# A change to a kernel

A Trainium2 kernel in raw Bass. Each change is traced through the code before it is run; then its result is given, and at the end why.

## The inputs

The reference program's inputs, by name, type and shape:

~~~text
x: float32 [32, 256, 28, 28]
L0_conv_alpha_a1: float32 [1]
L0_conv_beta_a1: float32 [1]
L0_conv_w1: float32 [256, 256, 3, 3]
L0_conv_g1: float32 [256]
L0_conv_b1: float32 [256]
L0_conv_pos1: float32 [256]
L0_conv_neg1: float32 [256]
L0_conv_alpha_a2: float32 [1]
L0_conv_beta_a2: float32 [1]
L0_conv_w2: float32 [256, 256, 3, 3]
L0_conv_g2: float32 [256]
L0_conv_b2: float32 [256]
L0_conv_pos2: float32 [256]
L0_conv_neg2: float32 [256]
~~~

## The kernel

This version passes the check below. Parts that the changes do not touch are left out, as marked.

~~~python
import concourse.bass as bass
from concourse import mybir
from concourse.alu_op_type import AluOpType as ALU
from contextlib import ExitStack
IMAGES, CHANNELS, SIDE = 32, 256, 28
PIX = SIDE * SIDE
HALVES = CHANNELS // 128
PAD = SIDE + 2
TAPS = 9
ROWS = SIDE // 2
TILE = ROWS * SIDE
KINDS = 4
QUAD = 4
QUADS = IMAGES // QUAD
GROUPS = KINDS * HALVES
FAN = CHANNELS * TAPS
IMG = HALVES * PIX
SBOX = (ROWS + 2) * PAD
EPS = 1e-5
PARTS = 3
VALS = 1 + TAPS
WEIGHT_LOADS = 2
LAG = 3
G, B, POS, NEG = 0, 2, 4, 6
PER_LAYER = 8
ALPHA, BETA = 16, 18
PARAMS = 20
C_SEL, C_PLACE, C_ID, C_MASK, C_LO, CONSTS = 0, 1024, 2048, 2176, 2176 + TILE, 2176 + TILE + 2
def binary_resnet_block(nc, x, w1, w2, params, consts, out):
    fp32, bf16, i16 = mybir.dt.float32, mybir.dt.bfloat16, mybir.dt.int16
    ACT = mybir.ActivationFunctionType
    AX = mybir.AxisListType
    ds = bass.ds
    ctx = ExitStack()
    with ctx:
        def sb(name, shape, dt):
            return ctx.enter_context(nc.sbuf_tensor(name, shape, dt))
        def pb(name, shape, dt):
            return ctx.enter_context(nc.psum_tensor(name, shape, dt))
        def sem(name):
            return ctx.enter_context(nc.semaphore(name))
# ... lines 42 to 45 left out
        V = sb("V", [128, 2, HALVES, 2, 2 * ROWS * PAD], bf16)
        M = sb("M", [128, 2, KINDS, HALVES, TILE], i16)
# ... lines 48 to 74 left out
        D = sb("D", [128, HALVES, 128], bf16)
        DT = sb("DT", [128, CHANNELS], bf16)
# ... lines 77 to 81 left out
        def col(n):
            cursor[0] += n
            return small[:, cursor[0] - n:cursor[0]]
        nbeta = col(2)
        alpha = col(2)
# ... lines 87 to 106 left out
        SCR = (IMAGES - 14) * IMG
# ... lines 108 to 148 left out
        placed_dve = sem("placed_dve")
        q_ready = sem("q_ready")
        halves_added = sem("halves_added")
        v_ready = sem("v_ready")
        group_done = sem("group_done")
        pair_copied = sem("pair_copied")
        mid_ready = sem("mid_ready")
        conv_ready = sem("conv_ready")
        half_ready = sem("half_ready")
        chan_done = sem("chan_done")
        chan_all = sem("chan_all")
        chan_copied = sem("chan_copied")
        pool_step = sem("pool_step")
        box_ready = sem("box_ready")
        stat_term = sem("stat_term")
        stat_used = sem("stat_used")
        squared = sem("squared")
        fin_term = sem("fin_term")
        fin_used = sem("fin_used")
        layer_ready = sem("layer_ready")
        straight_ready = sem("straight_ready")
        relu_ready = sem("relu_ready")
        out_ready = sem("out_ready")
        x1_dram = nc.dram_tensor("x1_dram", (IMAGES, CHANNELS, PIX), fp32).ap()
        def dram_image(a, n):
            return a[ds(n, 1), :, :].rearrange("o (h p) n -> p (o h) n", p=128)
        def transformed(j, m, h):
            a = V[:, j % 2, h, 0 if m in (0, 3) else 1, :]
            if m in (0, 3):
                return a.rearrange("p (t two c) -> p t two c", two=2, c=PAD)[:, :, m // 3, :]
            return a.rearrange("p (m t c) -> p m t c", m=2, c=PAD)[:, m - 1, :, :]
        def conv_image(n, o=None):
            if o is None:
                return conv[:, ds(n * IMG, IMG)]
            return conv[:, ds(n * IMG + o * PIX, PIX)]
        PLACE_ORDER = [0, 2, 1, 3]
        PLACED_ACT = [0, 4, 7, 11]
        def first_image(k):
            return k // 2 if k % 2 == 0 else IMAGES - QUAD + k // 2
        FIRST_ENDS = 5
        OPENING_SUMS = {(0, 5): 0, (1, 3): 1, (1, 5): 2, (2, 1): 3, (2, 7): 4, (3, 3): 5}
        def first_bank(c):
            return (prod[:, 0:2, :], prod[:, 2:4, :], term, prod[:, 2:4, :], term)[c]
        def stats_at(g, first, last, j, k, layer=0):
            def place(back):
                return (g - 1, j + QUAD - back) if j < back else (g, j - back)
            found = []
            if last and j == 3:
                slots = {1: (2, 0), 2: (2, 1), 5: (1, 0), 6: (1, 1)}
            elif last and j == 2:
                slots = {1: (3, 0), 2: (3, 1), 5: (2, 0), 6: (2, 1)}
            elif first and j < LAG:
                slots = {}
            elif first and layer == 1:
                slots = {5: (LAG, 0), 7: (LAG, 1)}
            else:
                slots = {2: (LAG, 0), 6: (LAG, 1)}
            if k in slots:
                back, o = slots[k]
                found.append((*place(back), o))
            return found
        def stats_before(g, first, last, j):
            return 2 * (QUAD * g + j - LAG)
        block = ctx.enter_context(nc.Block())
        @block.sync
        def _(sp):
            def load_weights(w, o):
                for c in range(WEIGHT_LOADS):
                    part = slice(c * FAN // WEIGHT_LOADS, (c + 1) * FAN // WEIGHT_LOADS)
                    sp.dma_start(wraw[:, o, part], w[o * 128:(o + 1) * 128, part]).then_inc(w_loaded[o][c], 16)
            for o in range(HALVES):
                load_weights(w1, o)
            sp.dma_start(cst[:, :], consts.bitcast(bf16)).then_inc(const_loaded, 16)
            for j in range(QUAD):
                sp.dma_start(xs[:, j, :, :], dram_image(x, j)).then_inc(x_loaded[j], 16)
# ... lines 224 to 226 left out
            with sp.Fori(1, QUADS) as g:
                for j in range(QUAD):
                    sp.wait_ge(q_ready, 2 * (QUAD * g + j) - 6)
                    sp.dma_start(xs[:, j, :, :], dram_image(x, QUAD * g + j)).then_inc(x_loaded[j], 16)
            sp.wait_ge(conv_ready, IMAGES - 1)
# ... lines 232 to 236 left out
            def store_output(g, k, image):
                sp.wait_ge(out_ready, 2 * (8 * g + k + 1))
                sp.dma_start(dram_image(out, image), ring[k]).then_inc(out_stored[k], 16)
# ... lines 240 to 247 left out
        def _(pe):
            def turn_weights(layer, k):
# ... lines 250 to 254 left out
                if layer == 0:
                    bank = prod[:, k % 4, :]
                    if k >= 4:
                        pe.wait_ge((wturn_act, wturn_dve)[k % 2], (k - 4) // 2 + 1)
                else:
                    bank = spare[:, :]
                    if k:
# ... lines 262 to 267 left out
                            wtr[:, o, m, kw * CHANNELS + h * 128:kw * CHANNELS + h * 128 + 128], ident)
                last.then_inc(wturn_done, 1)
            def turn_rows(nth):
                pe.wait_ge(rows_ready, nth + 1)
                if nth == 1:
                    pe.wait_ge(wturn_act, 8)
                    pe.wait_ge(wturn_dve, 8)
                elif nth:
                    pe.wait_ge(rows_copied, nth)
                if nth == 3:
                    pe.wait_ge(placed_act, PLACED_ACT[nth])
                for o in range(HALVES):
                    last = nc.tensor.transpose(spare[:, :].bitcast(bf16)[:, o * 128:(o + 1) * 128], D[:, o, :], ident)
                last.then_inc(rows_turned, 1)
            def place_rows(nth, k, bank):
                if k == 0:
                    pe.wait_ge(rows_copied, nth + 1)
                for i in range(2):
                    rj = 2 * k + i
                    last = nc.tensor.matmul(bank[:, 256 * i:256 * i + 256],
                                            cst[:, C_PLACE + 128 * rj:C_PLACE + 128 * rj + 128], DT[:, :],
                                            start=True, stop=True)
                last.then_inc(placed, 1)
            def place_beside(nth, k):
                if k == 0:
                    turn_rows(nth)
                elif k <= 4:
                    if k > 1:
                        pe.wait_ge(placed_act, PLACED_ACT[nth] + k - 1)
                    place_rows(nth, k - 1, spare[:, :])
            def place_at_once(nth):
                turn_rows(nth)
                for i, k in enumerate(PLACE_ORDER):
                    place_rows(nth, k, prod[:, i, :])
            def channel_sums(layer, n, j, added):
                if added:
                    pe.wait_ge(halves_added, n - QUAD - 1)
                    images = [both[:, :, :]]
                else:
                    pe.wait_ge(q_ready, 2 * (IMAGES * layer + n) + 2)
                    images = [q[:, j, h, :, :] for h in range(HALVES)]
                sums_to = chan[:, 0:SBOX].rearrange("p (a b) -> p a b", b=PAD)
                for r in range(2):
                    for i, image in enumerate(images):
                        start = j == 0 and r == 0 and i == 0
                        rows, cols = ((0, ROWS + 2), (0, PAD)) if start else ((1 - r, ROWS + 2 - r), (1, PAD - 1))
                        last = nc.tensor.matmul(
                            sums_to[:, rows[0]:rows[1], cols[0]:cols[1]],
                            cst[:, C_SEL + 128 * (4 * r + j):C_SEL + 128 * (4 * r + j) + 128],
                            image[:, ROWS * r + rows[0]:ROWS * r + rows[1], cols[0]:cols[1]],
                            start=start, stop=(j == QUAD - 1 and r == 1 and i == len(images) - 1))
                last.then_inc(chan_done, 1)
            def spread(operand, g, j, o, ready, bank):
                for r in range(2):
                    last = nc.tensor.matmul(bank[:, r, 0:TILE], operand[:, r, j, o * 128:(o + 1) * 128],
                                            box[:, ds(g, 1), :].rearrange("p a b -> p (a b)"), start=True, stop=True)
                last.then_inc(ready, 1)
            def stat_spread(layer, g, j, o, bank=term):
                if bank is not term:
                    pe.wait_ge(pair_copied, GROUPS // 2 * IMAGES * (layer + 1) - 1)
                elif layer == 0:
                    if not (isinstance(g, int) and g == 0 and j == 0 and o == 0):
                        pe.wait_ge(stat_used, 2 * (QUAD * g + j) + o)
                else:
                    pe.wait_ge(stat_used, 2 * (IMAGES + QUAD * g + j) + o)
                if j == 0 and o == 0:
                    pe.wait_ge(box_ready, QUADS * layer + g + 1)
                if isinstance(g, int) and g == 0 and j == 0 and o == 0:
                    pe.wait_ge(placed_act, PLACED_ACT[2 * layer] + 4)
                spread(place_stat, g, j, o, stat_term, bank)
            def products(layer, n, j, k, first):
                o, m = k // KINDS, k % KINDS
                if k == 0:
                    pe.wait_ge(v_ready, IMAGES * layer + n + 1)
                if k % 2 == 0 and (not first or j > 0 or k >= 4 or layer > 0):
                    pe.wait_ge(pair_copied, GROUPS // 2 * (IMAGES * layer + n) + k // 2 - 1)
                i = 0
                for h in range(HALVES):
                    for kw in range(3):
                        last = nc.tensor.matmul(prod[:, k % 4, 0:TILE], wino[layer][:, h, m, kw, o * 128:(o + 1) * 128],
                                                transformed(j, m, h)[:, :, kw:kw + SIDE], start=(i == 0), stop=(i == 5))
                        i += 1
                if k % 2:
                    last.then_inc(group_done, 1)
            def fin_spread(g, j, o, first_ever, stat_before):
                if not first_ever:
                    pe.wait_ge(fin_used, 2 * (QUAD * g + j) + o)
                if stat_before is not None:
                    pe.wait_ge(stat_used, stat_before)
                spread(place_fin, g, j, o, fin_term, term)
            def quad(layer, g, first, last, second=False):
                for j in range(QUAD):
                    n = QUAD * g + j
                    has_fin = layer == 1 and not last
                    opening = layer == 1 and first
                    for k in range(GROUPS):
                        if opening and (j, k) == (0, 2):
                            pe.wait_ge(fin_used, 4)
                        if opening and j == 0:
                            c = FIRST_ENDS + k - 1
                            if k and c < 2 * QUAD:
                                pe.wait_ge(fin_used, c)
                                spread(place_fin, 0, c // 2, c % 2, fin_term, term)
                            elif k in (4, 6):
                                fin_spread(1, 0, (k - 4) // 2, False, None)
                        elif has_fin and k in (0, 4):
                            o = k // 4
                            done = stats_before(g, first, last, j) if o == 0 else stats_before(g, first, last, j) + 1
                            if first:
                                done = 0
                            fin_spread(g + 1, j, o, False, 2 * IMAGES + done)
                        for sg, sj, o in stats_at(g, first, last, j, k, layer):
                            if has_fin:
                                pe.wait_ge(fin_used, 2 * (QUAD * (g + 1) + j) + (1 if k == 2 else 2))
                            elif layer == 1 and last and j == 0 and o == 0:
                                pe.wait_ge(fin_used, 2 * IMAGES)
                            stat_spread(layer, sg, sj, o)
                        if opening:
                            if (j, k) in OPENING_SUMS:
                                summed = OPENING_SUMS[j, k]
                                if summed == QUAD:
                                    pe.wait_ge(chan_copied, QUADS + 1)
                                channel_sums(layer, summed, summed % QUAD, False)
                        elif k == 3 and first and j == 0:
                            channel_sums(layer, 0, 0, False)
                            channel_sums(layer, 1, 1, False)
                        if not opening and k == (5 if layer == 0 and not last and j != 1 else 3) \
                                and not (last and j >= 2):
                            jj = (j + 2) % QUAD
                            gg = g + (j + 2) // QUAD
                            if jj == 0:
                                pe.wait_ge(chan_copied, QUADS * layer + gg)
                            channel_sums(layer, QUAD * gg + jj, jj, layer == 0 and not first)
                        products(layer, n, j, k, first)
                        if first and j == 2:
                            place_beside(2 * layer, k)
                        if second and j == 1:
                            turn_weights(1, k)
            def layer_end(layer):
                for o in range(HALVES):
                    stat_spread(layer, QUADS - 1, QUAD - 1, o, (term, prod[:, 0:2, :])[o])
            for k in range(HALVES * KINDS):
                turn_weights(0, k)
            pe.wait_ge(wturn_act, 4)
            pe.wait_ge(wturn_dve, 4)
            quad(0, 0, True, False)
            quad(0, 1, False, False, second=True)
            with pe.Fori(2, QUADS - 1) as g:
                quad(0, g, False, False)
            quad(0, QUADS - 1, False, True)
            layer_end(0)
            place_at_once(1)
            pe.wait_ge(placed_act, PLACED_ACT[1] + 1)
            pe.wait_ge(placed_dve, 1)
            for c in range(FIRST_ENDS):
                if c == 1:
                    pe.wait_ge(placed_act, PLACED_ACT[1] + 3)
                if c >= 3:
                    pe.wait_ge(fin_used, c - 1)
                spread(place_fin, 0, c // 2, c % 2, fin_term, first_bank(c))
            pe.wait_ge(chan_copied, QUADS)
            quad(1, 0, True, False)
            with pe.Fori(1, QUADS - 1) as g:
                quad(1, g, False, False)
            quad(1, QUADS - 1, False, True)
            layer_end(1)
            pe.wait_ge(pair_copied, IMAGES * GROUPS)
            place_at_once(3)
            pe.wait_ge(placed_act, PLACED_ACT[3] + 3)
            pe.wait_ge(placed_dve, 2)
            def end_image(pos, g, j):
                for o in range(HALVES):
                    if not (isinstance(pos, int) and pos == 0):
                        pe.wait_ge(fin_used, 2 * (IMAGES + pos) + o - 1)
                    spread(place_fin, g, j, o, fin_term, prod[:, 2 * o:2 * o + 2, :])
# ... lines 443 to 448 left out
        def _(act):
            def weight_signs(layer, o):
                act.wait_ge(wmean_ready, 2 * layer + o + 1)
                if layer == 1:
                    act.wait_ge(wtr_ready, o + 1)
                    act.wait_ge(tapsum_ready, o + 1)
                nc.scalar.activation(wsgn[:, o, :, :].rearrange("p k (w i) -> p (k w) i", w=3),
                                     wraw[:, o, :].rearrange("p (i k) -> p k i", k=TAPS),
                                     ACT.Sign, bias=nbeta[:, o:o + 1]).then_inc(wsign_ready, 1)
            def copy_weights(layer, k):
                act.wait_ge(wturn_done, 8 * layer + k + 1)
                bank = prod[:, k % 4, :] if layer == 0 else spare[:, :]
                nc.scalar.activation(wino[layer][:, k // KINDS, k % KINDS, :, :].rearrange("p a b -> p (a b)"),
                                     bank.bitcast(bf16)[:, 0:768], ACT.Copy).then_inc(wturn_act, 1)
            def take_root(nth):
                act.wait_ge(var_ready, nth + 1)
                nc.scalar.activation(root[:, :], t[0][:, :], ACT.Sqrt).then_inc(root_ready, 1)
            def copy_rows(nth):
                act.wait_ge(rows_turned, nth + 1)
                nc.scalar.activation(DT[:, :], spare[:, :].bitcast(bf16)[:, 0:CHANNELS], ACT.Copy).then_inc(rows_copied, 1)
            def copy_place(nth, i, operand, bank, k=None):
                act.wait_ge(placed, 4 * nth + i + 1)
                k = i if k is None else k
                nc.scalar.activation(operand[:, k // 2, 2 * (k % 2):2 * (k % 2) + 2, :].rearrange("p a b -> p (a b)"),
                                     bank, ACT.Copy).then_inc(placed_act, 1)
            def signs(layer, g, j, o, waits_slot):
                n = QUAD * g + j
                if layer == 0:
                    if o == 0:
                        act.wait_ge(x_loaded[j], 16 * (g + 1))
                else:
                    act.wait_ge(layer_ready, 2 * n + o + 1)
                if waits_slot and o == 0:
                    act.wait_ge(chan_done, IMAGES * layer + n - 3)
                    act.wait_ge(v_ready, IMAGES * layer + n - 3)
                nc.scalar.activation(q[:, j, o, 1:SIDE + 1, 1:SIDE + 1],
                                     xs[:, j, o, :].rearrange("p (r c) -> p r c", c=SIDE), ACT.Sign,
                                     bias=sgn_b[layer][:, o:o + 1], scale=sgn_a[layer][:, o:o + 1]).then_inc(q_ready, 1)
            def maxout(g, j, o):
                n = QUAD * g + j
                if isinstance(g, int) and g == 0 and j == 0:
                    act.wait_ge(x_summed, o + 1)
                else:
                    act.wait_ge(x_added[o][j], 16 * g if j == 0 else 16 * (g + 1))
                if not (isinstance(g, int) and g == 0 and j == 0):
                    act.wait_ge(layer_ready, 2 * n + o - 1)
                nc.scalar.activation(straight[:, o, :], xs[:, j, o, :], ACT.Copy,
                                     scale=lin[0][:, o:o + 1]).then_inc(straight_ready, 1)
            def copy_pair(layer, n, j, i, first):
                o, m = i // 2, 2 * (i % 2)
                act.wait_ge(group_done, GROUPS // 2 * (IMAGES * layer + n) + i + 1)
                if i == 0 and (not first or j >= 2 or layer > 0):
                    act.wait_ge(conv_ready, IMAGES * layer + n - 1)
                nc.scalar.activation(M[:, j % 2, m:m + 2, o, :], prod[:, m:m + 2, 0:TILE], ACT.Copy).then_inc(pair_copied, 1)
            def square(layer, g, j, o):
                n = QUAD * g + j
                act.wait_ge(stat_used, 2 * (IMAGES * layer + n) + o + 1)
                if not (layer == 0 and isinstance(g, int) and g == 0 and j == 0 and o == 0):
                    act.wait_ge(squared, 2 * (IMAGES * layer + n) + o)
                nc.scalar.activation(squares[:, :], z[:, o, :], ACT.Square,
                                     accum_out=zsq[:, o, ds(n, 1)]).then_inc(squared, 1)
            def copy_channel_sums(layer, g):
                act.wait_ge(chan_done, IMAGES * layer + QUAD * g + QUAD)
                if layer > 0 or not (isinstance(g, int) and g == 0):
                    act.wait_ge(box_ready, QUADS * layer + g)
                nc.scalar.activation(sums[:, :, :].rearrange("p a b -> p (a b)"), chan[:, 0:SBOX],
                                     ACT.Copy).then_inc(chan_copied, 1)
# ... lines 516 to 529 left out
            def quad(layer, g, first, last, second=False, steps=range(QUAD)):
                for j in steps:
                    n = QUAD * g + j
                    jj = (j + 3) % QUAD
                    gg = g + (j + 3) // QUAD
                    ahead = not (last and j >= 1)
                    placing = first and j == 2
                    def squares_at(*groups):
                        for k in groups:
                            for sg, sj, o in stats_at(g, first, last, j, k, layer):
                                square(layer, sg, sj, o)
                    def turned(k):
                        if second and j == 1:
                            copy_weights(1, k)
                    if layer == 1 and ahead:
                        maxout(gg, jj, 0)
                    if placing:
                        copy_rows(2 * layer)
# ... lines 548 to 552 left out
                    if layer == 1 and ahead:
                        maxout(gg, jj, 1)
                    if placing:
                        copy_place(2 * layer, 1, place_stat, spare[:, :])
# ... lines 557 to 561 left out
                    if ahead:
                        signs(layer, gg, jj, 0, not (first and j == 0) or layer == 1)
                    if placing:
                        copy_place(2 * layer, 3, place_stat, spare[:, :])
                    turned(4)
                    if j == (2 if layer == 1 and first else 1):
                        copy_channel_sums(layer, g)
                    squares_at(5)
                    copy_pair(layer, n, j, 2, first)
                    if layer == 0 and ahead:
                        signs(layer, gg, jj, 1, True)
                    turned(6)
                    squares_at(6)
                    copy_pair(layer, n, j, 3, first)
                    squares_at(7)
                    if layer == 1 and ahead:
                        signs(layer, gg, jj, 1, True)
                    if layer == 0 and first and j == 0:
                        take_root(0)
# ... lines 581 to 584 left out
            def layer_end(layer):
                for o in range(HALVES):
                    square(layer, QUADS - 1, QUAD - 1, o)
# ... lines 588 to 628 left out
            def end_images(g, first):
                for k in range(8):
                    for o in range(HALVES):
# ... lines 632 to 634 left out
                        elif o == 0:
                            act.wait_ge(x1_added[k], 16 * g + (0 if k % 2 else 16))
                        if not first or k >= 2:
                            act.wait_ge(out_ready, count - 3)
                        nc.scalar.activation(straights[:, k % 2, o, :], ring[k][:, o, :], ACT.Copy,
# ... lines 640 to 647 left out
        def _(dve):
            steps = [0]
            def link(ins, meanwhile=None):
                steps[0] += 1
                ins.then_inc(small_step, 1)
                if meanwhile:
                    meanwhile()
                dve.wait_ge(small_step, steps[0])
            ts, tt, stt = nc.vector.tensor_scalar, nc.vector.tensor_tensor, nc.vector.scalar_tensor_tensor
            def weight_means(layer, o):
                if layer == 1:
                    dve.wait_ge(wsign_ready, 2)
                for c in range(FAN // 384):
                    if c % (FAN // 384 // WEIGHT_LOADS) == 0:
                        dve.wait_ge(w_loaded[o][c // (FAN // 384 // WEIGHT_LOADS)], 16 * (layer + 1))
                    last = nc.vector.bn_stats(wst[:, o, c, :], wraw[:, o, c * 384:(c + 1) * 384])
                link(last)
                link(nc.vector.bn_aggr(wmv[:, o, :], wst[:, o, :, :].rearrange("p a b -> p (a b)")))
                ts(nbeta[:, o:o + 1], wmv[:, o, 0:1], -1.0, None, ALU.mult).then_inc(wmean_ready, 1)
            def weight_transform(layer, o):
                dve.wait_ge(wsign_ready, 2 * layer + o + 1)
                if layer == 1:
                    dve.wait_ge(wturn_done, 8)
                g0, g1, g2 = (wsgn[:, o, k, :] for k in range(3))
                ts(wtr[:, o, 0, :], g0, 2.0, None, ALU.mult)
                link(tt(wtr[:, o, 1, :], g0, g2, ALU.add))
                link(tt(wtr[:, o, 2, :], wtr[:, o, 1, :], g1, ALU.subtract))
                tt(wtr[:, o, 1, :], wtr[:, o, 1, :], g1, ALU.add)
                ts(wtr[:, o, 3, :], g2, 2.0, None, ALU.mult).then_inc(wtr_ready, 1)
            def copy_weights(layer, k):
                dve.wait_ge(wturn_done, 8 * layer + k + 1)
                bank = prod[:, k % 4, :] if layer == 0 else spare[:, :]
                nc.vector.tensor_copy(wino[layer][:, k // KINDS, k % KINDS, :, :].rearrange("p a b -> p (a b)"),
                                      bank.bitcast(bf16)[:, 0:768]).then_inc(wturn_dve, 1)
            def tap_sums(o):
                nc.vector.tensor_reduce(tapsum[:, o, :], wsgn[:, o, :, :].rearrange("p k (w i) -> p (k w) i", w=3),
                                        axis=AX.X, op=ALU.add).then_inc(tapsum_ready, 1)
            def ask_root(layer):
                nc.vector.tensor_copy(t[0][:, :], wmv[:, :, 1]).then_inc(var_ready, 1)
            def position_values(layer):
# ... lines 688 to 691 left out
                link(tt(t[1][:, :], t[1][:, :], root[:, :], ALU.add))
                link(ts(alpha[:, :], t[1][:, :], 0.5, None, ALU.mult))
                link(ts(halfk[layer][:, :], alpha[:, :], prm[:, ALPHA + layer:ALPHA + layer + 1], 0.5, ALU.mult, ALU.mult))
                link(nc.vector.reciprocal(t[1][:, :], alpha[:, :]))
                link(tt(t[1][:, :], t[1][:, :], wmv[:, :, 0], ALU.mult))
                link(ts(vals[layer][:, :, 0], t[1][:, :], 2.0, None, ALU.mult))
                link(ts(t[2][:, :], vals[layer][:, :, 0], float(CHANNELS), None, ALU.mult))
                tt(ksquare[layer][:, :], halfk[layer][:, :], halfk[layer][:, :], ALU.mult)
                tt(kgamma[layer][:, :], halfk[layer][:, :], prm[:, PER_LAYER * layer + G:PER_LAYER * layer + G + 2],
                   ALU.mult)
                for o in range(HALVES):
                    link(ts(vals[layer][:, o, 1:VALS], tapsum[:, o, :], 2.0, t[2][:, o:o + 1], ALU.mult, ALU.add))
                link(ts(vals[layer][:, :, 1:VALS], vals[layer][:, :, 1:VALS], prm[:, BETA + layer:BETA + layer + 1], None,
                        ALU.mult))
            def rows(values, nth):
                def lay(part, source):
                    nc.vector.tensor_copy(D[:, :, part], source[:, :, 0])
                    nc.vector.tensor_copy(D[:, :, PARTS + part], source[:, :, 0])
                    return nc.vector.tensor_copy(D[:, :, 32 + TAPS * part:32 + TAPS * (part + 1)], source[:, :, 1:VALS])
                if nth:
                    dve.wait_ge(rows_turned, nth)
# ... lines 713 to 719 left out
            def norm_coefficients(layer):
# ... lines 721 to 723 left out
                link(nc.vector.tensor_reduce(var[:, :], zsq[:, :, :], axis=AX.X, op=ALU.add))
                ts(mean[:, :], t[2][:, :], 1.0 / count, None, ALU.mult)
                link(stt(t[1][:, :], t[2][:, :], 1.0 / count ** 2, t[2][:, :], ALU.mult, ALU.mult))
                link(stt(var[:, :], var[:, :], 1.0 / count, t[1][:, :], ALU.mult, ALU.subtract))
                link(stt(t[1][:, :], var[:, :], 0.0, ksquare[layer][:, :], ALU.max, ALU.mult))
                ts(t[0][:, :], t[1][:, :], EPS, None, ALU.add).then_inc(var_ready, 1)
                middle = 1 + TAPS // 2
                tt(vals[layer][:, :, middle], vals[layer][:, :, middle], mean[:, :], ALU.subtract)
                if layer == 1:
                    tt(kgamma[layer][:, :], kgamma[layer][:, :], turn[0][:, :], ALU.mult)
                    tt(bias[:, :], prm[:, at + B:at + B + 2], turn[0][:, :], ALU.mult)
                else:
                    nc.vector.tensor_copy(bias[:, :], prm[:, at + B:at + B + 2])
                dve.wait_ge(var_ready, 3 + layer)
                link(ts(half[:, :], t[0][:, :], -0.5, None, ALU.mult))
                dve.wait_ge(root_ready, 3 + layer)
                link(nc.vector.reciprocal(t[1][:, :], root[:, :]))
# ... lines 741 to 744 left out
                for o in range(HALVES):
                    last = ts(fvals[:, o, :], vals[layer][:, o, :], scale[:, o:o + 1], None, ALU.mult)
                link(last)
                link(tt(fvals[:, :, middle], fvals[:, :, middle], bias[:, :], ALU.add))
            def sign_coefficients():
                for l in range(2):
                    a = prm[:, ALPHA + l:ALPHA + l + 1]
                    ts(t[0][:, l:l + 1], a, 0.0, None, ALU.is_gt)
                    link(ts(t[1][:, l:l + 1], a, 0.0, None, ALU.is_lt))
                    for o in range(HALVES):
                        link(tt(sgn_a[l][:, o:o + 1], t[0][:, l:l + 1], t[1][:, l:l + 1], ALU.subtract))
                    last = ts(sgn_b[l][:, :], sgn_a[l][:, :], prm[:, BETA + l:BETA + l + 1], -1.0, ALU.mult, ALU.mult)
                last.then_inc(sign_ready, 1)
            def maxout_coefficients():
                dve.wait_ge(sign_ready, 1)
                for l in range(2):
                    p = prm[:, PER_LAYER * l + POS:PER_LAYER * l + POS + 2]
                    n = prm[:, PER_LAYER * l + NEG:PER_LAYER * l + NEG + 2]
                    link(tt(t[1][:, :], p, n, ALU.subtract))
                    link(ts(t[2][:, :], t[1][:, :], -1.0, None, ALU.mult))
                    link(tt(bend[l][:, :], t[1][:, :], t[2][:, :], ALU.max))
                    link(ts(t[3][:, :], t[1][:, :], 0.0, 2.0, ALU.is_ge, ALU.mult))
                    link(ts(turn[l][:, :], t[3][:, :], -1.0, None, ALU.add))
                    if l == 0:
                        link(tt(lin[l][:, :], n, turn[l][:, :], ALU.mult))
                        link(tt(other[:, :], p, turn[l][:, :], ALU.mult))
                    else:
                        link(tt(lin[l][:, :], n, turn[0][:, :], ALU.mult))
                        link(tt(bend[l][:, :], bend[l][:, :], turn[0][:, :], ALU.mult))
                tt(sgn_a[1][:, :], sgn_a[1][:, :], turn[0][:, :], ALU.mult).then_inc(act_ready, 1)
            def transform(layer, n, j, waits_slot):
                dve.wait_ge(q_ready, 2 * (IMAGES * layer + n) + 2)
                if waits_slot:
                    dve.wait_ge(group_done, GROUPS // 2 * (IMAGES * layer + n - 1))
                r = 2 * ROWS
                tt(V[:, j % 2, :, 0, :].rearrange("p h (r c) -> p h r c", c=PAD), q[:, j, :, 0:r, :], q[:, j, :, 2:r + 2, :],
                   ALU.subtract)
                d1, d2 = (q[:, j, :, k:k + r - 1:2, :] for k in (1, 2))
                v12 = V[:, j % 2, :, 1, :].rearrange("p h (m r c) -> p h m r c", m=2, c=PAD)
                tt(v12[:, :, 0, :, :], d1, d2, ALU.add)
                tt(v12[:, :, 1, :, :], d2, d1, ALU.subtract).then_inc(v_ready, 1)
            def add_halves(n, j):
                dve.wait_ge(q_ready, 2 * n + 2)
                dve.wait_ge(chan_done, n)
                inner = slice(1, SIDE + 1)
                tt(both[:, inner, inner], q[:, j, 0, inner, inner], q[:, j, 1, inner, inner],
                   ALU.add).then_inc(halves_added, 1)
            def rows_of(y, m, both_mids, tiles, pairs, dims, mid, ready):
                m = [k.rearrange(tiles, c=SIDE) for k in m]
                both_mids = both_mids.rearrange(tiles, c=SIDE)
                y = y.rearrange(pairs, **dims)
                even, odd = (y[..., k, :] for k in range(2))
                tt(both_mids, m[1], m[2], ALU.add).then_inc(mid_ready, 1)
                tt(odd, m[1], m[2], ALU.subtract).then_inc(mid_ready, 1)
                dve.wait_ge(mid_ready, mid + 1)
                tt(even, m[0], both_mids, ALU.add)
                dve.wait_ge(mid_ready, mid + 2)
                tt(odd, odd, m[3], ALU.subtract).then_inc(ready, 1)
            def combine_half(layer, o):
                done = IMAGES * (layer + 1) - 1
                dve.wait_ge(pair_copied, GROUPS // 2 * done + 2 * (o + 1))
                m = [M[:, (QUAD - 1) % 2, k, o, :] for k in range(KINDS)]
                if o == 0:
                    dve.wait_ge(conv_ready, done)
                count = 2 * done + 2 * layer + 2 * o
                rows_of(conv_image(IMAGES - 1, o), m, msum[:, o, :], "p (t c) -> p t c", "p (t two c) -> p t two c",
                        dict(two=2, c=SIDE), count, (half_ready, conv_ready)[o])
            def combine(layer, n, j):
                done = IMAGES * layer + n
                mid = 2 * done + 2 * layer
                dve.wait_ge(pair_copied, GROUPS // 2 * (done + 1))
                m = [M[:, j % 2, k, :, :] for k in range(KINDS)]
                if not (layer == 0 and isinstance(n, int) and n == 0):
                    dve.wait_ge(conv_ready, done)
                rows_of(conv_image(n), m, msum[:, :, :], "p o (t c) -> p o t c", "p (o t two c) -> p o t two c",
                        dict(o=HALVES, two=2, c=SIDE), mid, conv_ready)
            def statistics(layer, n, o, bank=term):
                count = 2 * (IMAGES * layer + n) + o + 1
                dve.wait_ge(stat_term, count)
                if isinstance(n, int) and n == IMAGES - 1:
                    dve.wait_ge(*((half_ready, layer + 1), (conv_ready, IMAGES * (layer + 1)))[o])
                elif o == 0:
                    dve.wait_ge(conv_ready, IMAGES * layer + n + 1)
                if not (layer == 0 and isinstance(n, int) and n == 0):
                    dve.wait_ge(squared, count - 2)
                two = "p (r c) -> p r c"
                stt(z[:, o, :].rearrange(two, r=2), conv_image(n, o).rearrange(two, r=2), 1.0, bank[:, :, 0:TILE],
                    ALU.mult, ALU.add, accum_out=zsum[:, o, ds(n, 1)]).then_inc(stat_used, 1)
            def normalize(count, n, o, slot, bank):
                dve.wait_ge(fin_term, count + 1)
                two = "p (r c) -> p r c"
                stt(slot[:, o, :].rearrange(two, r=2), conv_image(n, o).rearrange(two, r=2),
                    scale[:, o:o + 1], bank[:, :, 0:TILE], ALU.mult, ALU.add).then_inc(fin_used, 1)
            def normalize1(g, j, o, first):
                if not first and o == 0:
                    dve.wait_ge(x1_stored[j], 16 * g)
                    dve.wait_ge(q_ready, 2 * (IMAGES + QUAD * g + j - QUAD + 1))
                if first and o == 0:
                    dve.wait_ge(q_ready, 2 * (IMAGES - QUAD + j + 1))
                normalize(2 * (QUAD * g + j) + o, QUAD * g + j, o, xs[:, j, :, :], term)
            def bend1(g, j, o):
                dve.wait_ge(straight_ready, 2 * (QUAD * g + j) + o + 1)
                stt(xs[:, j, o, :], xs[:, j, o, :], other[:, o:o + 1], straight[:, o, :], ALU.mult,
                    ALU.max).then_inc(layer_ready, 1)
            def quad(layer, g, first, last, second=False, steps_here=range(QUAD)):
                for j in steps_here:
                    n = QUAD * g + j
                    fin = layer == 1 and not last
                    bent = layer == 1 and not (last and j >= 1)
                    gg, jj = g + (j + 3) // QUAD, (j + 3) % QUAD
                    turning = second and j == 1
                    def statistics_at(*groups):
                        for k in groups:
                            for sg, sj, o in stats_at(g, first, last, j, k, layer):
                                statistics(layer, QUAD * sg + sj, o)
                    if fin:
                        normalize1(g + 1, j, 0, False)
                    if not (last and j == 3):
                        transform(layer, n + 1, (j + 1) % QUAD, not (first and j == 0) or layer == 1)
                    if turning:
                        copy_weights(1, 1)
                    if layer == 0 and not first and not (last and j >= 2):
                        add_halves(n + 2, (j + 2) % QUAD)
                    statistics_at(1, 2)
                    if bent:
                        bend1(gg, jj, 0)
                    if fin:
                        normalize1(g + 1, j, 1, False)
                    if turning:
                        copy_weights(1, 3)
                    if not (first and j == 0):
                        combine(layer, n - 1, (j - 1) % QUAD)
                    if turning:
                        copy_weights(1, 5)
                    statistics_at(5, 6, 7)
                    if turning:
                        copy_weights(1, 7)
                    if bent:
                        bend1(gg, jj, 1)
                    if layer == 0 and first:
                        if j == 0:
                            for o in range(HALVES):
                                tap_sums(o)
                            position_values(0)
                            rows(vals[0], 0)
                        if j == 1:
                            maxout_coefficients()
                        if j >= 1:
                            weight_means(1, j - 1) if j <= 2 else weight_transform(1, 0)
                    if second and j == 0:
                        weight_transform(1, 1)
                    if second and j == 1:
                        ask_root(1)
                    if second and j in (1, 2):
                        tap_sums(j - 1)
                    if second and j == 3:
                        position_values(1)
            def layer_end(layer):
                for o in range(HALVES):
                    combine_half(layer, o)
                    statistics(layer, IMAGES - 1, o, (term, prod[:, 0:2, :])[o])
                dve.wait_ge(stat_used, 2 * IMAGES * (layer + 1))
                dve.wait_ge(squared, 2 * IMAGES * (layer + 1))
            def copy_place(nth):
                dve.wait_ge(placed, 4 * nth + 2)
                k = PLACE_ORDER[1]
                nc.vector.tensor_copy(place_fin[:, k // 2, 2 * (k % 2):2 * (k % 2) + 2, :].rearrange("p a b -> p (a b)"),
                                      prod[:, 1, :]).then_inc(placed_dve, 1)
# ... lines 913 to 933 left out
            def end_first(j, o):
                c = 2 * j + o
                dve.wait_ge(q_ready, 2 * (IMAGES - QUAD + j + 1))
                normalize(c, j, o, xs[:, j, :, :], first_bank(c) if c < FIRST_ENDS else term)
            dve.wait_ge(first_loaded, 16)
            for o in range(HALVES):
# ... lines 940 to 974 left out
            def bend_out(g, k, o):
                dve.wait_ge(relu_ready, 2 * (8 * g + k) + o + 1)
                stt(ring[k][:, o, :], ring[k][:, o, :], turn[1][:, o:o + 1], straights[:, k % 2, o, :], ALU.mult,
                    ALU.add).then_inc(out_ready, 1)
            def end_images(g, first, behind):
                for k in range(8):
                    for o in range(HALVES):
# ... lines 982 to 987 left out
                        elif first:
                            normalize(count, first_image(k), o, ring[k], bank)
                        else:
                            if o == 0:
                                dve.wait_ge(out_stored[k], 16 * g)
                            normalize(count, 8 * g + k - QUAD, o, ring[k], bank)
                    if not first or k >= behind:
                        for o in range(HALVES):
                            bend_out(g if k >= behind else g - 1, (k - behind) % 8, o)
            behind = 3
            dve.wait_ge(chan_done, 2 * IMAGES)
            end_images(0, True, behind)
            with dve.Fori(1, IMAGES // 8) as g:
# ... lines 1001 to 1005 left out
        def _(pool):
# ... lines 1007 to 1029 left out
            def add_input(g, j, o):
                pool.wait_ge(fin_used, 2 * (QUAD * g + j) + o + 1)
                nc.gpsimd.dma_start(xs[:, j, o, :], x[ds(QUAD * g + j, 1), o * 128:(o + 1) * 128, :].rearrange(
                    "o p n -> p (o n)"), accum_op=ALU.add).then_inc(x_added[o][j], 16)
# ... lines 1034 to 1045 left out
            def quad(g, last, first=False):
                for j in range(QUAD):
                    if not last:
                        for o in range(HALVES):
                            add_input(g + 1, j, o)
                    if j == (2 if first else 1):
                        pool.wait_ge(fin_term, 2 * (QUAD * g + QUAD))
                        box_sums(1, g, 0)
# ... lines 1054 to 1057 left out
            for k in range(8):
# ... lines 1059 to 1064 left out
                pool.wait_ge(layer_ready, 2 * image + 2)
                pool.wait_ge(q_ready, 2 * (IMAGES + image) + 2)
                for o in range(HALVES):
                    pool.wait_ge(fin_used, 2 * (IMAGES + k) + o + 1)
# ... lines 1069 to 1074 left out
def shape_constants():
# ... lines 1076 to 1092 left out
    c[:, C_ID:C_ID + 128] = np.eye(128)
    return (c.view(np.uint32) >> 16).astype(np.uint16)
def kernel(**inputs):
    import numpy as np
    import concourse.bacc as bacc
    from concourse.bass_utils import run_bass_kernel_spmd as run
    def half_columns(name):
        return np.ascontiguousarray(inputs[name]).reshape(HALVES, 128).T
    params = np.concatenate(
        [half_columns(f"L0_conv_{k}{l}") for l in (1, 2) for k in ("g", "b", "pos", "neg")]
# ... lines 1103 to 1112 left out
    args = [nc.dram_tensor(k, a.shape, mybir.dt.from_np(a.dtype), kind="ExternalInput").ap() for k, a in arrays.items()]
    args.append(nc.dram_tensor("out", (IMAGES, CHANNELS, PIX), mybir.dt.float32, kind="ExternalOutput").ap())
    binary_resnet_block(nc, *args)
    r = run(nc, [arrays], core_ids=[0])
    return r.results[0]["out"].reshape(IMAGES, CHANNELS, SIDE, SIDE)
~~~

## The check

Each version is built for the chip and then run in the instruction-level simulator with its race detector on. The run must end, and the outputs must be finite and agree with the reference within bounds. A version can fail by a data race, a semaphore race, a deadlock, NaN or inf, wrong values, a read of memory that it has not written, or a refusal by the build. The simulator fills memory that was never written with NaN and refuses most reads of bytes that still belong to an earlier tile. The race detector takes semaphore waits and drains, with what follows from them, as order. Queue order serves between TensorE's matmuls and transposes, except in the row-tile case below; on another engine it does not order a compute instruction's write after an earlier compute instruction's read, whatever the distance. It also counts as data races, when nothing orders them, two engines on one PSUM bank and 32-partition quadrant, reads included; two matmuls from different row tiles of one tiling mode into one bank and quadrant; and two Pool instructions in which different Q7 cores both read or both write the same 16 partitions, the cores being counted from each operand's start partition. A wait on an engine's compute instruction covers its earlier compute instructions. Most reads of SBUF or PSUM bytes last written under another tensor's name are refused, padding included.

## Change 1, to the kernel above

~~~diff
--- before.py
+++ after.py
@@ -185,6 +185,10 @@
         PLACED_ACT = [0, 4, 7, 11]
         def first_image(k):
             return k // 2 if k % 2 == 0 else IMAGES - QUAD + k // 2
+        def halves_count(layer, g, j, first):
+            if first or layer == 1 and j % 2:
+                return None
+            return QUAD * g + j - QUAD - 1 if layer == 0 else IMAGES - QUAD - 4 + 2 * g + j // 2
         FIRST_ENDS = 5
         OPENING_SUMS = {(0, 5): 0, (1, 3): 1, (1, 5): 2, (2, 1): 3, (2, 7): 4, (3, 3): 5}
         def first_bank(c):
@@ -300,8 +304,8 @@
                 for i, k in enumerate(PLACE_ORDER):
                     place_rows(nth, k, prod[:, i, :])
             def channel_sums(layer, n, j, added):
-                if added:
-                    pe.wait_ge(halves_added, n - QUAD - 1)
+                if added is not None:
+                    pe.wait_ge(halves_added, added)
                     images = [both[:, :, :]]
                 else:
                     pe.wait_ge(q_ready, 2 * (IMAGES * layer + n) + 2)
@@ -387,17 +391,17 @@
                                 summed = OPENING_SUMS[j, k]
                                 if summed == QUAD:
                                     pe.wait_ge(chan_copied, QUADS + 1)
-                                channel_sums(layer, summed, summed % QUAD, False)
+                                channel_sums(layer, summed, summed % QUAD, None)
                         elif k == 3 and first and j == 0:
-                            channel_sums(layer, 0, 0, False)
-                            channel_sums(layer, 1, 1, False)
+                            channel_sums(layer, 0, 0, None)
+                            channel_sums(layer, 1, 1, None)
                         if not opening and k == (5 if layer == 0 and not last and j != 1 else 3) \
                                 and not (last and j >= 2):
                             jj = (j + 2) % QUAD
                             gg = g + (j + 2) // QUAD
                             if jj == 0:
                                 pe.wait_ge(chan_copied, QUADS * layer + gg)
-                            channel_sums(layer, QUAD * gg + jj, jj, layer == 0 and not first)
+                            channel_sums(layer, QUAD * gg + jj, jj, halves_count(layer, gg, jj, first))
                         products(layer, n, j, k, first)
                         if first and j == 2:
                             place_beside(2 * layer, k)
@@ -783,9 +787,9 @@
                 v12 = V[:, j % 2, :, 1, :].rearrange("p h (m r c) -> p h m r c", m=2, c=PAD)
                 tt(v12[:, :, 0, :, :], d1, d2, ALU.add)
                 tt(v12[:, :, 1, :, :], d2, d1, ALU.subtract).then_inc(v_ready, 1)
-            def add_halves(n, j):
-                dve.wait_ge(q_ready, 2 * n + 2)
-                dve.wait_ge(chan_done, n)
+            def add_halves(layer, n, j):
+                dve.wait_ge(q_ready, 2 * (IMAGES * layer + n) + 2)
+                dve.wait_ge(chan_done, IMAGES * layer + n)
                 inner = slice(1, SIDE + 1)
                 tt(both[:, inner, inner], q[:, j, 0, inner, inner], q[:, j, 1, inner, inner],
                    ALU.add).then_inc(halves_added, 1)
@@ -863,8 +867,8 @@
                         transform(layer, n + 1, (j + 1) % QUAD, not (first and j == 0) or layer == 1)
                     if turning:
                         copy_weights(1, 1)
-                    if layer == 0 and not first and not (last and j >= 2):
-                        add_halves(n + 2, (j + 2) % QUAD)
+                    if halves_count(layer, g, j, first) is not None and not (last and j >= 2):
+                        add_halves(layer, n + 2, (j + 2) % QUAD)
                     statistics_at(1, 2)
                     if bent:
                         bend1(gg, jj, 0)
~~~

### Trace

1. The diff, in order.
   - New `halves_count`: plain arithmetic giving a `halves_added` target or `None`.
   - `channel_sums`: tests `added is not None` and waits for that number; reads `both` or the two halves of `q`, writes `chan`.
   - `OPENING_SUMS` call and the two sums of the first quad: `False` becomes `None`.
   - General call: passes `halves_count(layer, gg, jj, first)`; layer 1 now uses `both` for some images.
   - `add_halves`: takes `layer`; its waits on `q_ready` and `chan_done` get a layer offset.
   - Vector `quad`: calls `add_halves` where `halves_count(layer, g, j, first)` is not `None`.

2. Do the two sides select the same images? The tensor queue passes `jj = (j + 2) % QUAD`, the vector queue passes `j`. Only `j % 2` matters for selection, and adding 2 modulo 4 keeps parity. Both exclude `first` and both exclude `last and j >= 2`. In layer 1 they select j = 0 and 2 in quads 1 to 6 and j = 0 in quad 7: images 6, 8, ..., 30, thirteen in all. The value the vector side computes is only tested against `None`; at layer 0, g=1, j=0 it is -1, still not `None`.

3. Are the targets right? Layer 0 adds images 6 to 31, 26 increments; the tensor target for image 6 is 4+2-4-1 = 1, and for image 31 it is 28+3-5 = 26. In layer 1 the first target is for gg=1, jj=2: 32-4-4+2+1 = 27, the 27th increment. Image 8 (gg=2, jj=0): 24+4+0 = 28. A middle trip, g=4, j=0, image 18 (gg=4, jj=2): 24+8+1 = 33; images 6 to 18 are seven additions, 26+7 = 33. Last, image 30 (gg=7, jj=2): 24+14+1 = 39 = 26+13. A target too low would let a stale `both` through; none is low, and none exceeds the total.

4. `None` versus zero: the opening and first-quad calls pass `None`, so they take the `q_ready` branch. In layer 0's first quad j=2,3 the sums of images 4 and 5 call `halves_count` with `first` true and get `None`. No call passes `False` any more, which would have been taken as a count.

5. Can `both` be overwritten while the tensor engine reads it? `dve.wait_ge(chan_done, IMAGES * layer + n)` with the passed n: for image 6 of layer 1 the wait is 38. `OPENING_SUMS` makes sums 0 to 5, so 32+6 = 38 means all sums before image 6 have completed. For image 8 it is 40: sums through image 7, including image 6's read of `both`. The increment sits on the last matmul, and matmuls complete in program order by the Trainium skill (TensorE page). Successive writes of `both` are ordered through that same chain. Closed.

6. Is `q` written before the read, and kept until after it? The addition waits for `q_ready` 2*(32+n)+2, both halves of the image. The slot's next writer is `signs` for image n+4, whose o=0 call waits `chan_done` 32+n+1, the sum of image n complete. That sum waited for `halves_added`, which rides on the addition that read `q`. So addition, sum, then overwrite are joined by semaphores. The o=1 call is later on the same queue, behind the same wait. The tensor queue lost its direct `q_ready` wait for these images, but no longer reads `q` there. Odd images keep it.

7. Does the matmul form still fit? With one image, i is 0 only. `start` at jj=0 reads rows 0:16, columns 0:30 of `both`, padding included, and layer 0 uses the same region. `add_halves` writes only the inner 28x28, so the border keeps whatever its setup wrote. Stop falls at jj=3, r=1, last of two images in layer 1. Mixing `both` for jj 0 and 2 with two halves for jj 1 and 3 accumulates in one group. The sum of two signs is in -2..2, exact in bf16. The declaration and border setup of `both` are in left-out lines; so whether another buffer shares its bytes in layer 1 is not visible.

8. Could the new wait close a cycle? The addition at vector step n needs the signs of image n+2, issued by the scalar queue at the end of step n-1. Its prerequisites include:
   - `layer_ready` for image n+2, from `bend1` at vector step n-1;
   - `copy_pair` of image n-1, from products at tensor step n-1, which need `v_ready` from vector step n-2;
   - `squares_at(6)` of step n-1, from `statistics` of vector step n-1;
   - `conv_ready` 32+n-2, combined by vector step n-2.
   None of these belongs to vector step n.

9. The `chan_done` side: sum n+1 is issued at tensor step n-1, k=3. If it is an odd image it waits only for `q_ready`. If it were even, its addition would sit in vector step n-1, earlier on that queue. For j=3 the preceding sum has jj=0 and waits `chan_copied` 8+gg; the scalar copy at j=1 needs sum 4g+3, issued at tensor j=1, k=3. No vector addition of the later step is involved.

10. Tensor step n before k=3: `fin_spread` at k=0 needs earlier `fin_used`; `stat_spread` at k=2 waits `fin_used` 2*(QUAD*(g+1)+j)+1, met by `normalize1(g + 1, j, 0, False)`, which stands before `add_halves`. `transform` also stands before it and needs `group_done` 4*(32+n), images through n-1. So can the tensor queue at k=3 starve the vector queue before its addition? No: `fin_term` for that normalisation is given at k=0. The k=4 wait for `statistics` of image n-3 follows both the sum and the addition.

11. Borders. Layer 1, g=1, j=0: image 6 signs come from scalar first-quad j=3, its `bend1` from vector first-quad j=3, sum 5 from (3,3); all earlier. Last quad, j=0: image 30 is signed at quad 6, j=3; no `fin` there, and the tensor wait `fin_used` 64 is met by quad 6. The end stage begins after `chan_done` 64, which covers the last read of `both`. The opening part of the vector layer-1 calls is partly left out; the printed callee excludes them by `first`.

12. Legality: `add_halves` is the existing instruction on existing tensors with the same shapes. `IMAGES - QUAD - 4 + 2 * g` uses integer-plus-expression forms already present in `2 * (IMAGES + QUAD * g + j)`. No memory grows.

13. Weighing: no fault follows from the printed lines. The riskiest new access is the layer-1 rewrite of `both` beside the tensor reads, closed by `dve.wait_ge(chan_done, IMAGES * layer + n)` and by targets 27 to 39 matching the increments. What remains open is unseen sharing of `both`. The forecast is a pass.

Verdict before the run: it passes the check (chance of passing: 88 in 100).

### Result

The version passed the check.

## Why change 1 passed

A near version deadlocked:

~~~text
DeadlockException: Deadlock detected!
simulate(): machine quiescent with 22 timeline(s) still parked — deadlock:
  Core 0: DVE waits for PE, PE waits for DVE.
  The program has branches, so an instruction said to be still to come may never run.
  Core 0: DVE is stuck at I-6697 (FusedRegOps, just before kernel.py:840): fin_term (Sem178) is 17 and mus
~~~

From that version to this one:

~~~diff
--- before.py
+++ after.py
@@ -189,5 +189,5 @@
             if first or layer == 1 and j % 2:
                 return None
-            return QUAD * g + j - QUAD - 1 if layer == 0 else IMAGES - QUAD + 2 * g + j // 2 - 2
+            return QUAD * g + j - QUAD - 1 if layer == 0 else IMAGES - QUAD - 4 + 2 * g + j // 2
         FIRST_ENDS = 5
         OPENING_SUMS = {(0, 5): 0, (1, 3): 1, (1, 5): 2, (2, 1): 3, (2, 7): 4, (3, 3): 5}
~~~

The layer-1 targets are where this could most easily have broken. Layer 0 makes 26 increments of `halves_added`. Layer 1 then adds only even images, starting with 6. With `IMAGES - QUAD - 4 + 2 * g + j // 2`, image 6 (`gg` 1, `jj` 2) waits for 24 + 2 + 1 = 27, exactly its own increment. Image 30 waits for 39, the last one. `dve.wait_ge(chan_done, IMAGES * layer + n)` keeps `both` from being rewritten before the earlier sums have read it.

The near version's formula gives 26 + 2 + 1 = 29 for image 6. The tensor queue then stops at k = 3 of quad 1, j = 0. It has issued 8 + 2 + 6 = 16 `fin_spread`-type signals in the opening, and a 17th at k = 0. The vector queue makes increment 27 and reaches `normalize1(g + 1, j, 1, False)`. There `dve.wait_ge(fin_term, count + 1)` needs 18, which the tensor queue would give only at k = 4. The message prints `fin_term (Sem178) is 17` and mutual waits of DVE and PE. It is cut off before the required value, so 18 and the tensor queue's exact wait are likely, from the code.

The deciding rule comes from the code: a wait must not ask for an increment that the producer can make only after the waiter moves on.

The trace in hindsight. The forecast was right. Step 3 decided it by matching targets 27, 28, 33 and 39 with the additions; steps 8 to 10 covered the waits around them, and step 10's order of k = 0, the sum at k = 3 and k = 4 is the place where the near version stopped. Steps 7 and 11 left open the declaration and border of `both` and the omitted opening code. The passing run settles those doubts for this check; it says nothing about the chip.

To carry over. When a counted semaphore's producer starts to skip iterations in a later phase, check the first and last wait targets against the running number of increments. A target even two too high can wait for work that lies behind the waiter.
